# A change to a kernel

A Trainium2 kernel in raw Bass. Each change is traced through the code before it is run; then its result is given, and at the end why.

## The inputs

From the reference program:

~~~python
kernel_name = 'mk_seq_postln_d1_jaxref_r4_418f78'
~~~

The reference program's inputs, by name, type and shape:

~~~text
L0_attn_resid: float32 [2, 2048, 256]
L0_attn_W_Q: float32 [256, 16, 64]
L0_attn_W_K: float32 [256, 16, 64]
L0_attn_W_V: float32 [256, 16, 64]
L0_attn_W_out: float32 [64, 16, 256]
L0_attn_b_out: float32 [256]
L0_ffn_ln_gamma: float32 [256]
L0_ffn_ln_beta: float32 [256]
L0_ffn_fc1_q: int32 [256, 1024]
L0_ffn_fc1_scales: float32 [2, 1024]
L0_ffn_fc1_bias: float32 [1024]
L0_ffn_fc2_q: int32 [1024, 256]
L0_ffn_fc2_scales: float32 [8, 256]
L0_ffn_fc2_bias: float32 [256]
~~~

## The kernel

This version passes the check below. Parts that the changes do not touch are left out, as marked.

~~~python
from contextlib import ExitStack
import concourse.bass as bass
from concourse import mybir
F32 = mybir.dt.float32
F32R = mybir.dt.float32r
BF16 = mybir.dt.bfloat16
F16 = mybir.dt.float16
I32 = mybir.dt.int32
ALU = mybir.AluOpType
ACT = mybir.ActivationFunctionType
AX = mybir.AxisListType
P = 128
B, S, D = 2, 2048, 256
H, C = 16, 64
F, G = 1024, 128
DT = D // P
FT = F // P
PAIRS = H // 2
UNITS = B * PAIRS
ST = S // P
QB = 512
NQ = S // QB
NBLK = 2 * NQ
TPB = QB // P
# ... lines 25 to 35 left out
SCORE = 16.0
SHIFT = 5.545177444479562 * SCORE
TOKB = B * NQ
def block_of(n):
    return n % 2, n // 2
SLOTS = [(n, s) for n in range(NBLK) for s in range(2 * (block_of(n)[1] + 1))]
SLOT0 = [min(i for i, (m, _) in enumerate(SLOTS) if m == n) for n in range(NBLK)]
SLOTN = [max(i for i, (m, _) in enumerate(SLOTS) if m == n) for n in range(NBLK)]
NSLOT = len(SLOTS)
def chunks_of(n):
    q = block_of(n)[1]
    return [("chunk", n, t, c) for c in range(q + 1) for t in range(TPB)]
def chunk_width(n, t, c):
    return QB if c < block_of(n)[1] else P * (t + 1)
def slot_tiles(n, s):
    first = TPB * block_of(n)[1]
    keys = (2 * s, 2 * s + 1) if 2 * s < first else (first, first + 3) if 2 * s == first else (first + 1, first + 2)
    return [(i, k, max(0, k - first)) for i, k in enumerate(keys)]
def slot_cols(n, s):
    (_, _, f), (_, _, g) = slot_tiles(n, s)
    return slice(P * f, 2 * QB - P * g)
def tile_col(u, f, t):
    return P * t if u == 0 else QB + P * (t - f)
# ... lines 59 to 64 stand in the diff
cccscspcsptcs
cpposscscccs
ppcpcsccspogstgppcs
pspcscsccpcps
pcszspoccsvs
pptvccsscppcscs
sccspppcpscoccs
ccsppppsszptccps
sccsscpcps
cpcsccscppcscs
poccgsppstspccpps
sccpsscpcs
pspsvcpsps
pocssccppccscs
pccpscsgppss
pztgpppsppsppss
ppogssvspps
pccccscpcscspcs
cpscpscpcgttss
pgpppspspppss
oz
""".split()
MAXES = 4
Z_BANKS = 1
RINGS = 4
LANES = 3
Z_BUFS = 3
FIRST_W = 2
# ... lines 93 to 104 stand in the diff
    if m == 0:
        for k, p in enumerate(range(FIRST_W, PAIRS)):
            steps[k + 1].append(("w_peak", 0, p))
# ... lines 108 to 114 stand in the diff
    for k, unit in enumerate((X_PEAK_UNIT, X_PEAK_UNIT + 1)):
# ... lines 116 to 134 stand in the diff
    if m:
        steps[STORE_STEP].append(("store", m - 1))
    return steps
def pair_order(m):
    slots = [(m, i) for i in range(AHEAD_SLOTS, NSLOT)] + [(m + 1, i) for i in range(AHEAD_SLOTS)]
    queue = {
        "s": [("scores", n, i, u) for n, i in slots for u in range(2)],
        "p": [("products", m, i, u) for i in range(NSLOT) for u in range(2)],
        "c": [("chunk", m, *x[1:]) for x in ALL_CHUNKS[AHEAD_CHUNKS:]] + [("chunk", m + 1, *x[1:]) for x in ALL_CHUNKS[:AHEAD_CHUNKS]],
        "t": [("turn", m, n) for n in range(AHEAD_TURNS, NBLK)] + [("turn", m + 1, n) for n in range(AHEAD_TURNS)],
        "g": [("group", m, g) for g in range(AHEAD_GROUPS, GROUPS)] + [("group", m + 1, g) for g in range(AHEAD_GROUPS)],
        "v": [("values", m + 1, u) for u in range(NQ)],
        "o": [("outputs", m, n) for n in range(NBLK)],
        "z": [("out", m, q) for q in range(NQ)],
    }
    side = background(m)
    order = [x for i in range(AHEAD_SLOTS) for x in side[i]]
    for letter in "".join(PATTERN):
        x = queue[letter].pop(0)
        if x[1] < UNITS:
            order.append(x)
        if x[0] == "scores" and x[1] == m and x[3] == 1:
            order += side[x[2]]
    assert not any(queue.values())
    return order if m < UNITS - 1 else order + [("store", m)]
def first_order():
# ... lines 161 to 176 stand in the diff
    return {x: r for r, x in enumerate(counted)}
RING_AT = places(("chunk", "turn", "values", "group", "peaks", "scales"))
LANE_AT = places(("scores",))
def peaks_before(at):
    seen = ORDER[:ORDER.index(at)]
    return sum((x[0] in ("w_peak", "x_peak", "wo_peak")) + (x[0] == "x_peak" and x[3] == NQ - 1) for x in seen)
def lane_place(m, i, u):
    return LANE_AT[("scores", m, i, u)]
def attention(nc, shared, ident, z_T, z_stored, z_power, early_in, wo_split, xT, wqkv, zT_dram, wout):
    with ExitStack() as ctx:
        def sb(name, shape, dt=F32):
            return ctx.enter_context(nc.sbuf_tensor(name, shape, dt))
        def sem(name):
            return ctx.enter_context(nc.semaphore(name))
        ident_b = sb("ident_b", [P, P], BF16)
        mask_q = sb("mask_q", [P, QB], BF16)
# ... lines 193 to 199 left out
        x_raw = shared[0][:, :].rearrange("p (u d t) -> p u d t", u=NQ, d=DT)
        x_hi = sb("x_hi", [P, B, DT, S], F16)
        x_lo = sb("x_lo", [P, B, DT, S], F16)
        w_raw_first = shared[1][:, 0:FIRST_W * DT * 3 * P].rearrange("p (g d n) -> p g d n", g=FIRST_W, d=DT)
        w_raw_rest = sb("w_raw_rest", [P, PAIRS - FIRST_W, DT, 3 * P])
        w_hi = sb("w_hi", [P, PAIRS, DT, 3 * P], F16)
        w_lo = sb("w_lo", [P, PAIRS, DT, 3 * P], F16)
        v = sb("v", [P, 2, ST, 2, VS], F16)
        p_full = sb("p_full", [P, NP, 2 * QB])
        p_hi = sb("p_hi", [P, NP, 2 * QB], F16)
        p_lo = sb("p_lo", [P, NP, 2 * QB], F16)
        row_max = sb("row_max", [P, MAXES, TPB, NQ])
# ... lines 212 to 215 left out
        wo_raw = shared[0][:, 0:PAIRS * D].rearrange("p (g d) -> p g d", g=PAIRS)
        wo_parts = shared[1][:, :].bitcast(F16).rearrange("p (a g d) -> p a g d", a=2, g=PAIRS)
        wo_full = shared[0][:, PAIRS * D:2 * PAIRS * D].rearrange("p (g d) -> p g d", g=PAIRS)
# ... lines 219 to 221 left out
        wo_scale = sb("wo_scale", [P, PAIRS])
        x_peak = sb("x_peak", [P, NQ])
        peak = sb("peak", [P, PEAKS])
        top = sb("top", [PEAKS, 1])
        top_diag = sb("top_diag", [PEAKS, PEAKS])
        bound = sb("bound", [P, PEAKS])
        power = sb("power", [P, PEAKS], I32)
        scale = sb("scale", [P, PEAKS], I32)
        qk_power = sb("qk_power", [P, PAIRS])
        q_scale = sb("q_scale", [P, B, PAIRS])
        psum = ctx.enter_context(nc.psum_tensor("psum", [P, 8, QB], F32))
# ... lines 233 to 236 left out
        x_loaded, w_loaded = [sem(f"x_loaded{u}") for u in range(NQ)], [sem("w_loaded0"), sem("w_loaded1")]
        peaked, topped, scaled = sem("peaked"), sem("topped"), sem("scaled")
        x_hi_done, x_split = sem("x_hi_done"), sem("x_split")
        w_hi_done, w_split = sem("w_hi_done"), sem("w_split")
        x_full_done, w_full_done = sem("x_full_done"), sem("w_full_done")
        x_split_late, w_split_late = sem("x_split_late"), sem("w_split_late")
        hi_ready = sem("hi_ready")
        copied = [sem("copied0"), sem("copied1")]
        v_hi_ready, v_ready = sem("v_hi_ready"), sem("v_ready")
        lane_ready, lane_read = sem("lane_ready"), sem("lane_read")
        ring_ready, ring_read = sem("ring_ready"), sem("ring_read")
        neg_ready = sem("neg_ready")
        probs_split = sem("probs_split")
        slot_used = sem("slot_used")
        rcp_ready = sem("rcp_ready")
        z_done, z_hi_done, z_split = sem("z_done"), sem("z_hi_done"), sem("z_split")
        z_turned = [sem(f"z_turned{q}") for q in range(NQ)]
        wo_loaded, wo_hi_done = sem("wo_loaded"), sem("wo_hi_done")
        block = ctx.enter_context(nc.Block())
        SHIFT_ROWS = 6
        CONSTS = 13
        def reach(eng, semaphore, value):
# ... lines 259 to 267 stand in the diff
            return psum[:, LANE + a % LANES, :]
        def z_bank(at):
            return psum[:, Z + at % Z_BANKS, 0:TPB * VZ].rearrange("p (t w) -> p t w", t=TPB)
        @block.sync
        def _(sp):
            def load_w(p0, p1):
                dst = w_raw_rest if p0 else w_raw_first
                sp.dma_start(dst[:, :, :, :], wqkv[p0:p1, :, :, :].rearrange("g p d n -> p g d n")
                             ).then_inc(w_loaded[int(p0 > 0)], 16)
            def load_x(b, u):
                if b:
                    sp.wait_ge(x_split, NQ)
# ... lines 280 to 286 stand in the diff
                for h in range(2):
                    sp.sem_inc(passed, 1)
                    sp.wait_ge(hi_ready, at * 2 + h + 1)
                    sp.sem_inc(passed, 1)
                    src, other = slice(C * h, C * h + C), slice(C - C * h, 2 * C - C * h)
                    a = (qa if kind == "q" else ka)[src, h, cols]
# ... lines 293 to 299 stand in the diff
                sp.sem_inc(passed, 1)
                sp.wait_ge(z_split, m * NQ + q + 1)
                sp.sem_inc(passed, 1)
                sp.dma_start_transpose(z_T[:, q, :, :].rearrange("p a (t c) -> p (a t) c", t=TPB),
# ... lines 304 to 310 stand in the diff
                                 zT_dram[0].rearrange("p g a t -> p g (a t)")).then_inc(early_in, 16)
                for q in range(NQ):
                    sp.wait_ge(z_turned[q], 16 * m + 16)
                    sp.sem_inc(passed, 1)
                b, p = m // PAIRS, m % PAIRS
                sp.dma_start(zT_dram[b * NQ:b * NQ + NQ, :, p:p + 1, :, :].rearrange("q p g a t -> p q (g a t)"),
                             z_T[:, :, :, :].rearrange("p q a t -> p q (a t)")).then_inc(z_stored, 16)
            for what, m, *x in ORDER:
                if what == "load_w":
                    load_w(*x)
                if what == "load_x":
                    load_x(*x)
                if what == "group":
                    copy_group(m, *x)
                if what == "load_wo":
# ... lines 326 to 331 left out
        def _(pool):
# ... lines 333 to 344 left out
            nc.gpsimd.affine_select(out=mask_q[:, QB - P:QB], in_=mask_q[:, QB - P:QB], compare_op=ALU.is_ge, fill=NEG, base=0,
# ... lines 346 to 351 left out
            rows += [(kb[r:r + TPB, h, :], SCORE) for h, r in ((0, C), (1, 0))]
            pool.wait_ge(consts, CONSTS)
            for k, (dst, value) in enumerate(rows):
                if k:
                    pool.wait_ge(shift_rows, k)
                nc.gpsimd.memset(dst, value).then_inc(shift_rows, 1)
            pool.wait_ge(shift_rows, SHIFT_ROWS)
            def low_probs(m, i):
                at = m * NSLOT + i
                cols = slot_cols(*SLOTS[i])
                pool.wait_ge(lane_read, lane_place(m, i, 1) + 1)
                nc.gpsimd.tensor_tensor(p_lo[:, at % NP, cols], p_full[:, at % NP, cols], p_hi[:, at % NP, cols],
                                        ALU.subtract).then_inc(probs_split, 1)
            def low_z(m, q):
# ... lines 366 to 387 stand in the diff
                if what == "out":
                    low_z(m, *x)
                if what == "wo":
                    low_wo(*x)
# ... lines 392 to 418 stand in the diff
                for h in range(2):
                    rows = slice(C * h, C * h + C)
                    dst = (qa if kind == "q" else ka)[rows, h, QB * u:QB * u + QB]
                    if kind == "q":
                        last = nc.scalar.activation(dst, bank[rows, :], ACT.Copy,
                                                    scale=q_scale[rows, m // PAIRS, m % PAIRS:m % PAIRS + 1])
                    else:
                        last = nc.scalar.activation(dst, bank[rows, :], ACT.Copy)
                    last.then_inc(hi_ready, 1)
            def probs(m, i, u):
                at, a = m * NSLOT + i, lane_place(m, i, u)
                _, _, f = slot_tiles(*SLOTS[i])[u]
                to = slice(tile_col(u, f, f), tile_col(u, f, TPB))
                if u == 0:
                    reach(act, slot_used, at - NP + 1)
                act.wait_ge(lane_ready, a + 1)
                nc.scalar.activation(p_hi[:, at % NP, to], lane_bank(a)[:, P * f:QB], ACT.Exp, scale=1.0 / SCORE)
                nc.scalar.activation(p_full[:, at % NP, to], lane_bank(a)[:, P * f:QB], ACT.Exp,
                                     scale=1.0 / SCORE).then_inc(lane_read, 1)
            def high_z(m, q):
# ... lines 439 to 453 stand in the diff
                    group(m, *x)
                if what == "scores":
                    probs(m, *x)
                if what == "out":
                    high_z(m, *x)
                if what == "wo":
                    split_wo(*x)
        @block.vector
        def _(dve):
            def bank_of(r):
                return psum[:, RING + r % RINGS, :]
            def values(r, m, u):
                t = slice(TPB * u, TPB * u + TPB)
                full = bank_of(r).rearrange("p (t h c) -> p t h c", t=TPB, h=2)
                nc.vector.tensor_copy(v[:, m % 2, t, :, 0:C], full).then_inc(v_hi_ready, 1)
                dve.wait_ge(v_hi_ready, m * NQ + u + 1)
                nc.vector.tensor_tensor(v[:, m % 2, t, :, V_LO:VS], full, v[:, m % 2, t, :, 0:C],
                                        ALU.subtract).then_inc(ring_read, 1)
            def chunk(r, m, n, t, c):
                w = chunk_width(n, t, c)
                bank, most = bank_of(r)[:, 0:w], row_max[:, n % MAXES, t, c:c + 1]
                if c == block_of(n)[1]:
                    nc.vector.tensor_tensor_reduce(out=bank, in0=bank, in1=mask_q[:, QB - w:QB], scale=1.0, scalar=NEG,
                                                   op0=ALU.add, op1=ALU.max, accum_out=most).then_inc(ring_read, 1)
                else:
                    nc.vector.reduce_max(most, bank, AX.X).then_inc(ring_read, 1)
                if ("chunk", n, t, c) == chunks_of(n)[-1]:
                    dve.wait_ge(ring_read, r + 1)
                    nc.vector.tensor_reduce(neg_max[:, n % 2, :], row_max[:, n % MAXES, :, 0:block_of(n)[1] + 1],
                                            axis=AX.X, op=ALU.max, negate=True).then_inc(neg_ready, 1)
            def turn(r, m, n):
                h, q = block_of(n)
                r0 = C if h == 0 else 0
                if m == 0 and n == 0:
                    dve.wait_ge(shift_rows, SHIFT_ROWS)
                nc.vector.scalar_tensor_tensor(
                    out=qb[r0:r0 + TPB, h, QB * q:QB * q + QB].rearrange("r (t c) -> r t c", t=TPB),
# ... lines 491 to 497 stand in the diff
                    src, other = slice(C * h, C * h + C), slice(C - C * h, 2 * C - C * h)
                    if kind == "q":
                        last = nc.vector.scalar_tensor_tensor(
                            out=qa[other, h, cols], in0=bank_of(r)[src, :],
                            scalar=q_scale[src, m // PAIRS, m % PAIRS:m % PAIRS + 1], in1=qa[src, h, cols],
                            op0=ALU.mult, op1=ALU.subtract)
                    else:
                        last = nc.vector.tensor_tensor(kb[src, h, cols], bank_of(r)[src, :], ka[src, h, cols], ALU.subtract)
                last.then_inc(ring_read, 1)
            def outputs(m, n):
                h, q = block_of(n)
                at = m * NBLK + n
                dve.wait_ge(slot_used, m * NSLOT + SLOTN[n] + 1)
                z = z_bank(at)
                nc.vector.reciprocal(z_rcp[:, at % 2, :], z[:, :, C]).then_inc(rcp_ready, 1)
                dve.wait_ge(rcp_ready, at + 1)
                reach(dve, z_split, m * NQ + q - 1)
                nc.vector.tensor_tensor(z_pair[:, q % 2, :, C * h:C * h + C], z[:, :, 0:C],
                                        z_rcp[:, at % 2, :].unsqueeze(2).to_broadcast([P, TPB, C]), ALU.mult).then_inc(z_done, 1)
            def x_peaks(m, b, u):
                dve.wait_ge(x_loaded[u], 16 * b + 16)
                nc.vector.tensor_reduce(x_peak[:, u:u + 1], x_raw[:, u, :, :], axis=AX.XY, op=ALU.max,
                                        apply_absolute_value=True).then_inc(peaked, 1)
                if u == NQ - 1:
                    dve.wait_ge(peaked, peaks_before(("x_peak", m, b, u)) + 1)
                    nc.vector.reduce_max(peak[:, X_PEAK[b]:X_PEAK[b] + 1], x_peak[:, :], AX.X).then_inc(peaked, 1)
            def w_peaks(p):
                dve.wait_ge(w_loaded[int(p >= FIRST_W)], 16)
                nc.vector.tensor_reduce(peak[:, 1 + 3 * p:4 + 3 * p], w_raw(p).rearrange("p d (k n) -> p k d n", k=3),
                                        axis=AX.XY, op=ALU.max, apply_absolute_value=True).then_inc(peaked, 1)
            def wo_peaks(m, u):
                if u == 0:
                    dve.wait_ge(wo_loaded, 16)
                g0 = WO_PART * u
                nc.vector.tensor_reduce(peak[:, WO_PEAK + g0:WO_PEAK + g0 + WO_PART], wo_raw[:, g0:g0 + WO_PART, :], axis=AX.X,
# ... lines 533 to 538 left out
            def peaks(r, c0, c1):
                n = c1 - c0
                if c0 == 0:
# ... lines 542 to 544 left out
            def scales(r, c0, c1):
                step(nc.vector.tensor_scalar(bound[:, c0:c1], bank_of(r)[:, 0:c1 - c0], TINY, None, ALU.max))
                bits = bound[:, c0:c1].bitcast(I32)
                nc.vector.tensor_scalar(scale[:, c0:c1], bits, EXPONENT, EXPONENT, ALU.bitwise_and, ALU.bitwise_xor)
                step(nc.vector.tensor_scalar(power[:, c0:c1], bits, EXPONENT, None, ALU.bitwise_and))
                powers = power[:, :].bitcast(F32)
                w_powers = powers[:, 1:1 + 3 * PAIRS].rearrange("p (g k) -> p g k", k=3)
                if c0 == WO_PEAK:
                    step(nc.vector.tensor_tensor(wo_power[:, :], w_powers[:, :, 2], powers[:, c0:c1], ALU.mult))
                    step(nc.vector.reduce_max(wo_top[:, :], wo_power[:, :], AX.X))
                    step(nc.vector.tensor_scalar(wo_inverse[:, :], wo_top[:, :].bitcast(I32), EXPONENT, None, ALU.bitwise_xor))
                    nc.vector.tensor_scalar(wo_scale[:, :], w_powers[:, :, 2], wo_inverse[:, :].bitcast(F32), None, ALU.mult)
                    for b in range(B):
                        last = nc.vector.tensor_scalar(z_power[:, b:b + 1], powers[:, X_PEAK[b]:X_PEAK[b] + 1], wo_top[:, :],
                                                       0.125, ALU.mult, ALU.mult)
                    step(last)
                    dve.sem_inc(scaled, 1)
                    dve.sem_inc(ring_read, 1)
                    return
                batch, pairs = (1, slice(0, PAIRS)) if c0 == X_PEAK[1] else (0, slice(max(0, c0 - 1) // 3, (c1 - 1) // 3))
# ... lines 565 to 567 left out
                x_power = powers[:, X_PEAK[batch]:X_PEAK[batch] + 1]
                step(nc.vector.tensor_scalar(q_scale[:, batch, pairs], qk_power[:, pairs], x_power, x_power, ALU.mult, ALU.mult))
                dve.sem_inc(scaled, 1)
                dve.sem_inc(ring_read, 1)
            def split_x(b, u):
                dve.wait_ge(x_hi_done, b * NQ + u + 1)
                nc.vector.scalar_tensor_tensor(out=x_lo[:, b, :, QB * u:QB * u + QB], in0=x_raw[:, u, :, :],
                                               scalar=scale[:, X_PEAK[b]:X_PEAK[b] + 1].bitcast(F32),
                                               in1=x_hi[:, b, :, QB * u:QB * u + QB], op0=ALU.mult,
                                               op1=ALU.subtract).then_inc(x_split, 1)
            def split_w(p):
                for k in range(3):
                    cols, s = slice(P * k, P * k + P), 1 + 3 * p + k
                    dve.wait_ge(w_hi_done, 3 * p + k + 1)
                    last = nc.vector.scalar_tensor_tensor(out=w_lo[:, p, :, cols], in0=w_raw(p)[:, :, cols],
                                                          scalar=scale[:, s:s + 1].bitcast(F32), in1=w_hi[:, p, :, cols],
                                                          op0=ALU.mult, op1=ALU.subtract)
                last.then_inc(w_split, 1)
            for what, m, *x in ORDER:
# ... lines 587 to 589 left out
                if what == "chunk":
                    chunk(r, m, *x)
                if what == "turn":
                    turn(r, m, *x)
                if what == "values":
                    values(r, m, *x)
                if what == "group":
                    group(r, m, *x)
                if what == "outputs":
                    outputs(m, *x)
                if what == "wo_peak":
                    wo_peaks(m, *x)
                if what == "x_peak":
                    x_peaks(m, *x)
                if what == "w_peak":
                    w_peaks(*x)
                if what == "peaks":
# ... lines 607 to 615 stand in the diff
            def ring_bank(r):
# ... lines 617 to 623 stand in the diff
                    pe.wait_ge(*w_parts_ready(p))
                bank = ring_bank(r)
                cols, w = slice(QB * u, QB * u + QB), slice(P * "qk".index(kind), P * "qk".index(kind) + P)
                terms = [(a[:, p, d, w], c[:, b, d, cols]) for d in range(DT) for a, c in ((w_hi, x_hi), (w_hi, x_lo), (w_lo, x_hi))]
                for k, (lhsT, rhs) in enumerate(terms):
                    last = nc.tensor.matmul(bank, lhsT, rhs, start=(k == 0), stop=(k == len(terms) - 1))
                last.then_inc(ring_ready, 1)
            def values(r, m, u):
                b, p = m // PAIRS, m % PAIRS
                pe.wait_ge(*x_parts_ready(b, u))
                pe.wait_ge(*w_parts_ready(p))
                bank = ring_bank(r)
                w = slice(2 * P, 3 * P)
                for t in range(TPB):
                    cols = slice(QB * u + P * t, QB * u + P * t + P)
                    terms = [(a[:, b, d, cols], c[:, p, d, w]) for d in range(DT) for a, c in ((x_hi, w_hi), (x_hi, w_lo), (x_lo, w_hi))]
                    for k, (lhsT, rhs) in enumerate(terms):
                        last = nc.tensor.matmul(bank[:, P * t:P * t + P], lhsT, rhs, start=(k == 0), stop=(k == len(terms) - 1))
                last.then_inc(ring_ready, 1)
            def chunk(r, m, n, t, c):
                h, q = block_of(n)
# ... lines 645 to 651 stand in the diff
                bank = ring_bank(r)
                last = nc.tensor.matmul(bank[:, 0:w], qa[:, h, P * tile:P * tile + P], ka[:, h, QB * c:QB * c + w],
                                        start=True, stop=True)
                last.then_inc(ring_ready, 1)
            def turn(r, m, n):
                pe.wait_ge(neg_ready, m * NBLK + n + 1)
                nc.tensor.transpose(ring_bank(r)[0:TPB, 0:P], neg_max[:, n % 2, :], ident[:, :]).then_inc(ring_ready, 1)
            def peaks(r, m, c0, c1):
                pe.wait_ge(peaked, peaks_before(("peaks", m, c0, c1)))
                nc.tensor.transpose(ring_bank(r)[0:c1 - c0, 0:P], peak[:, c0:c1], ident[:, :]).then_inc(ring_ready, 1)
            def scales(r, m, c0, c1):
                pe.wait_ge(ring_read, RING_AT[("peaks", m, c0, c1)] + 1)
                nc.tensor.matmul(ring_bank(r)[:, 0:c1 - c0], ones[0:c1 - c0, :], top_diag[0:c1 - c0, 0:c1 - c0], start=True,
                                 stop=True).then_inc(ring_ready, 1)
            def scores(m, i, u):
# ... lines 667 to 671 left out
                cols = slice(QB * q + P * f, QB * q + QB)
                to = lane_bank(a)[:, P * f:QB]
                keys = slice(P * k, P * k + P)
                nc.tensor.matmul(to, ka[:, h, keys], qa[:, h, cols], start=True, stop=False)
                if s == 0 and u == 0:
                    pe.wait_ge(ring_read, RING_AT[("turn", m, n)] + 1)
                last = nc.tensor.matmul(to, kb[:, h, keys], qb[:, h, cols], start=False, stop=k < TPB * q)
# ... lines 679 to 681 left out
            def products(m, i, u):
# ... lines 683 to 685 left out
                if u == 0:
                    pe.wait_ge(probs_split, at + 1)
                    if i == 0:
                        pe.wait_ge(ring_read, RING_AT[("values", m, NQ - 1)] + 1)
                _, k, f = slot_tiles(n, s)[u]
                for t in range(f, TPB):
# ... lines 692 to 694 left out
                    cols = slice(tile_col(u, f, t), tile_col(u, f, t) + P)
                    last = (n, s, u) == last_slot_tile(n, t)
                    nc.tensor.matmul(z, p_hi[:, at % NP, cols], v[:, m % 2, k, h, 0:VZ], start=(k == 0 and t == 0),
                                     stop=False, skip_group_check=True)
                    nc.tensor.matmul(z[:, 0:C], p_hi[:, at % NP, cols], v[:, m % 2, k, h, V_LO:VS], start=False,
                                     stop=False, skip_group_check=True)
                    done = nc.tensor.matmul(z, p_lo[:, at % NP, cols], v[:, m % 2, k, h, 0:VZ],
# ... lines 702 to 705 left out
            for what, m, *x in ORDER:
                if (what, m, *x) in RING_AT:
                    r = RING_AT[(what, m, *x)]
                if what == "chunk":
                    chunk(r, m, *x)
                if what == "turn":
                    turn(r, m, *x)
                if what == "values":
                    values(r, m, *x)
                if what == "group":
                    group(r, m, *x)
# ... lines 717 to 720 left out
                if what == "scores":
                    scores(m, *x)
                if what == "products":
                    products(m, *x)
def feed_forward(nc, shared, identF, z_stored, z_power, early_in, wo_split, x, zT_dram, b_out, gamma, beta, q1, s1, b1, q2, s2, b2, out):
    with ExitStack() as ctx:
        def sb(name, shape, dt=F32):
            return ctx.enter_context(nc.sbuf_tensor(name, shape, dt))
        def sem(name):
            return ctx.enter_context(nc.semaphore(name))
        z_first = shared[0][:, :].bitcast(F16).rearrange("p (g a t) -> p g a t", g=PAIRS, a=2)
        z_rest = sb("z_rest", [P, 2, PAIRS, 2, QB], F16)
        z_bufs = [z_first, z_rest[:, 0], z_rest[:, 1]]
        wo_parts = shared[1][:, :].bitcast(F16).rearrange("p (a g d) -> p a g d", a=2, g=PAIRS)
        res = sb("res", [P, 2, TPB, D])
        w1_hi, w1_lo = sb("w1_hi", [P, DT, F], F32R), sb("w1_lo", [P, DT, F], F32R)
        w2_hi, w2_lo = sb("w2_hi", [P, FT, D], F32R), sb("w2_lo", [P, FT, D], F32R)
        w_full = sb("w_full", [P, DT * F])
        w2_full = w_full[:, :].rearrange("p (k d) -> p k d", k=FT)
        a_hi, a_lo = sb("a_hi", [P, FT, QB], F32R), sb("a_lo", [P, FT, QB], F32R)
        fulls = sb("fulls", [P, DT + 2, QB])
        hT, a_full = fulls[:, 0:DT, :], fulls[:, DT:DT + 2, :]
# ... lines 743 to 745 left out
        q1s = base[:, :, :, :].rearrange("p k t d -> p (k t d)").bitcast(I32).rearrange("p (k f) -> p k f", k=DT)
        s1s = sums_y[:, :, :, :].rearrange("p a t d -> p (a t d)").rearrange("p (k f) -> p k f", k=DT)
# ... lines 748 to 750 left out
        gam, bet, b1_s = sb("gam", [P, DT]), sb("bet", [P, DT]), sb("b1_s", [P, FT])
        xs = sb("xs", [P, 2, TPB, D])
        preload = sb("preload", [P, 1])
        hT_hi, hT_lo = sb("hT_hi", [P, DT, QB], F32R), sb("hT_lo", [P, DT, QB], F32R)
# ... lines 755 to 757 left out
        psum = ctx.enter_context(nc.psum_tensor("psum2", [P, 8, QB], F32))
# ... lines 759 to 777 left out
        W_STEPS = 3
        MLAG = 3
        @block.sync
        def _(sp):
            for started in (stored[0], stored[1]):
                sp.sem_inc(started, START)
            def load_z(i):
# ... lines 785 to 787 left out
                if i == NQ:
# ... lines 789 to 795 left out
            for k in range(DT):
# ... lines 797 to 830 left out
        def _(pool):
            pool.sem_inc(a_split, START)
            def step(i, k, more):
                for f in range(FT):
                    pool.wait_ge(act_ready, i * FT + f + 1 + START)
                    nc.gpsimd.tensor_tensor(a_lo[:, f, :], a_full[:, f % 2, :], a_hi[:, f, :].bitcast(F32),
                                            ALU.subtract).then_inc(a_split, 1)
            pool.wait_ge(w2_high, 1)
            nc.gpsimd.tensor_tensor(w2_lo[:, :, :], w2_full, w2_hi[:, :, :].bitcast(F32), ALU.subtract).then_inc(w2_low, 1)
            over_blocks(pool, step)
        @block.tensor
        def _(pe):
            for started in (fc1_ready, fc2_used):
                pe.sem_inc(started, START)
            def passes(psum_out, stationary, moving, first, last):
                for n, (a, b) in enumerate(((0, 0), (0, 1), (1, 0))):
# ... lines 847 to 849 left out
            def out_projection(i):
# ... lines 851 to 854 left out
                for g in range(PAIRS):
                    for t in range(TPB):
                        cols = slice(P * t, P * t + P)
                        last = passes(psum[:, WO + t // 2, D * (t % 2):D * (t % 2) + D], (z[:, g, 0, cols], z[:, g, 1, cols]),
                                      (wo_parts[:, 0, g, :], wo_parts[:, 1, g, :]), g == 0 and t % 2 == 0, g == PAIRS - 1)
                last.then_inc(wo_ready, 1)
            def turn(i):
                pe.wait_ge(norm_ready, i + 1)
                for d in range(DT):
# ... lines 864 to 866 left out
            def fc1(i, f):
                pe.wait_ge(act_ready, i * FT + max(0, f - 1) + START)
                cols = slice(P * f, P * f + P)
                for d in range(DT):
                    last = passes(psum[:, FC + f % 2, :], (w1_hi[:, d, cols], w1_lo[:, d, cols]), (hT_hi[:, d, :], hT_lo[:, d, :]),
                                  d == 0, d == DT - 1)
                last.then_inc(fc1_ready, 1)
            def fc2(i, f):
# ... lines 875 to 877 left out
                    pe.wait_ge(fc2_read, i + START)
                for t in range(TPB):
                    cols = slice(P * t, P * t + P)
                    last = passes(psum[:, ZO + t // 2, D * (t % 2):D * (t % 2) + D], (a_hi[:, f, cols], a_lo[:, f, cols]),
                                  (w2_hi[:, f, :], w2_lo[:, f, :]), f == 0 and t % 2 == 0, f == FT - 1)
                last.then_inc(fc2_used, 1)
            def step(i, k, more):
                pe.wait_ge(hT_ready, i + 1)
                for f in range(FT + MLAG):
                    if f < FT:
                        fc1(i, f)
                    if more and f == FT:
                        turn(i + 1)
                    if f >= MLAG:
# ... lines 892 to 898 stand in the diff
            turn(0)
            pe.wait_ge(w1_split, W_STEPS)
            over_blocks(pe, step)
        @block.scalar
        def _(act):
            act.sem_inc(act_ready, START)
            act.sem_inc(preloaded, START)
            def root(n):
                act.wait_ge(var_ready, n + 1)
                nc.scalar.activation(std[:, :], var_e[:, :], ACT.Sqrt).then_inc(std_ready, 1)
            def step(i, k, more):
                for f in range(FT):
                    act.wait_ge(fc1_ready, i * FT + f + 1 + START)
                    act.wait_ge(fc2_used, i * FT + START)
                    act.wait_ge(a_split, i * FT + max(0, f - 1) + START)
                    for dst in (a_hi[:, f, :], a_full[:, f % 2, :]):
                        last = nc.scalar.activation(dst, psum[:, FC + f % 2, :], ACT.Silu, bias=b1_s[:, f:f + 1])
                    last.then_inc(act_ready, 1)
                    if more and f in ROOTS_AT:
                        root(3 * i + 2 + ROOTS_AT.index(f))
# ... lines 919 to 928 left out
            nc.scalar.activation(w2_hi[:, :, :], w2_full, ACT.Copy).then_inc(w2_high, 1)
# ... lines 930 to 933 left out
        def _(dve):
# ... lines 935 to 943 left out
            def split(chain, full, hi, lo):
                chain.done(nc.vector.tensor_copy(hi, full))
                chain.done(nc.vector.tensor_tensor(lo, full, hi.bitcast(F32), ALU.subtract))
# ... lines 947 to 949 left out
            def normalise(chain, src, dst, n):
# ... lines 951 to 960 left out
                for t in range(TPB):
                    last = nc.vector.tensor_scalar(dst[:, t, :], src[:, t, :], mv[:, t, 0:1], rstd[:, t:t + 1],
                                                   ALU.subtract, ALU.mult)
                return last
            NORMS, LAST = 9, 3
            def to_norms(i, k, n):
# ... lines 967 to 970 left out
                b = i // NQ
# ... lines 972 to 981 left out
            def to_hT(i):
                dve.wait_ge(hT_ps, i + 1)
                for dst in (hT_hi, hT):
                    for d in range(DT):
                        last = nc.vector.tensor_scalar(dst[:, d, :], psum[:, HT + d, :], gam[:, d:d + 1], bet[:, d:d + 1],
# ... lines 987 to 989 left out
                nc.vector.tensor_tensor(hT_lo[:, :, :], hT[:, :, :], hT_hi[:, :, :].bitcast(F32), ALU.subtract).then_inc(hT_ready, 1)
# ... lines 991 to 1005 left out
            dve.wait_ge(q1_in, 16 * (1 + DT))
            chain = Chain(w1_split, 0)
            dequantise(chain, q1s, s1s)
            split(chain, w_full[:, :].rearrange("p (k n) -> p k n", k=DT), w1_hi[:, :, :], w1_lo[:, :, :])
# ... lines 1010 to 1017 left out
def build(nc, x, xT, wqkv, wout, b_out, gamma, beta, q1, s1, b1, q2, s2, b2, out):
    zT_dram = nc.dram_tensor("zT_dram", [TOKB, P, PAIRS, 2, QB], F16, kind="Internal").ap()
    with ExitStack() as ctx:
        shared = [ctx.enter_context(nc.sbuf_tensor(name, [P, n], F32)) for name, n in (("shared_z", PAIRS * QB), ("shared_w", PAIRS * D))]
        z_power = ctx.enter_context(nc.sbuf_tensor("z_power", [P, B], F32))
        ident = ctx.enter_context(nc.sbuf_tensor("ident", [P, P], F32))
        z_T = ctx.enter_context(nc.sbuf_tensor("z_T", [P, NQ, 2, QB], F16))
        z_stored = ctx.enter_context(nc.semaphore("z_stored"))
        early_in, wo_split = ctx.enter_context(nc.semaphore("early_in")), ctx.enter_context(nc.semaphore("wo_split"))
        attention(nc, shared, ident, z_T, z_stored, z_power, early_in, wo_split, xT, wqkv, zT_dram, wout)
        feed_forward(nc, shared, ident, z_stored, z_power, early_in, wo_split, x, zT_dram, b_out, gamma, beta, q1, s1, b1, q2, s2, b2, out)
def kernel(**inputs):
# ... lines 1030 to 1034 left out
    xT = x.reshape(B, S, DT, P).transpose(0, 3, 2, 1)
    w = np.stack([a["attn_W_Q"], a["attn_W_K"], a["attn_W_V"]]).reshape(3, DT, P, PAIRS, 2 * C)
    wqkv = w.transpose(3, 2, 1, 0, 4).reshape(PAIRS, P, DT, 3 * P)
    wout = a["attn_W_out"].reshape(C, PAIRS, 2, D).transpose(2, 0, 1, 3).reshape(P, PAIRS, D)
    arrays = {
        "x": x, "xT": xT, "wqkv": wqkv, "wout": wout, "b_out": a["attn_b_out"],
        "gamma": a["ffn_ln_gamma"].reshape(DT, P).T, "beta": a["ffn_ln_beta"].reshape(DT, P).T,
# ... lines 1042 to 1046 left out
    d = {n.removesuffix("_dram"): nc.dram_tensor(n, v.shape, mybir.dt.from_np(v.dtype), kind="ExternalInput").ap()
         for n, v in arrays.items()}
    out = nc.dram_tensor("out_dram", (B, S, D), F32, kind="ExternalOutput").ap()
# ... lines 1050 to 1052 left out
~~~

## The check

Each version is built for the chip and then run in the instruction-level simulator with its race detector on. The run must end, and the outputs must be finite and agree with the reference within bounds. A version can fail by a data race, a semaphore race, a deadlock, NaN or inf, wrong values, a read of memory that it has not written, or a refusal by the build. The simulator fills memory that was never written with NaN and refuses most reads of bytes that still belong to an earlier tile. The race detector takes semaphore waits and drains, with what follows from them, as order. Queue order serves between TensorE's matmuls and transposes, except in the row-tile case below; on another engine it does not order a compute instruction's write after an earlier compute instruction's read, whatever the distance. It also counts as data races, when nothing orders them, two engines on one PSUM bank and 32-partition quadrant, reads included; two matmuls from different row tiles of one tiling mode into one bank and quadrant; and two Pool instructions in which different Q7 cores both read or both write the same 16 partitions, the cores being counted from each operand's start partition. A wait on an engine's compute instruction covers its earlier compute instructions. Most reads of SBUF or PSUM bytes last written under another tensor's name are refused, padding included.

## Change 1, to the kernel above

~~~diff
--- before.py
+++ after.py
@@ -59,6 +59,7 @@
 def last_slot_tile(n, t):
     return max((n, s, i) for m, s in SLOTS if m == n for i, _, f in slot_tiles(n, s) if f <= t)
 GROUP_LIST = [("q", 0), ("q", 1), ("q", 2), ("k", 0), ("k", 1), ("k", 2), ("q", 3), ("k", 3)]
+FIRST_GROUPS = [(kind, u) for u in range(NQ) for kind in "qk"]
 GROUPS = len(GROUP_LIST)
 AHEAD_SLOTS, AHEAD_GROUPS, AHEAD_CHUNKS, AHEAD_TURNS = 2, 6, 12, 2
 PATTERN = """
@@ -93,12 +94,14 @@
 WO_PEAK = 1 + 3 * PAIRS + 1
 PEAKS = WO_PEAK + PAIRS
 X_PEAK = [0, WO_PEAK - 1]
-W_STEP = 14
-X_PEAK_UNIT, X_PEAK_STEPS, X_SPLIT_UNIT, X_SPLIT_STEPS = 1, [8, 22], 4, [10, 24]
-WO_PEAK_UNIT, WO_PEAK_STEPS, WO_SPLIT_UNIT, WO_SPLIT_STEP = 8, [10, 24], 11, 14
-CHAIN_STEPS = [20, 22]
+W_STEPS = [12, 22, 32]
+X_PEAK_UNIT, X_PEAK_STEPS, X_SPLIT_UNIT, X_SPLIT_STEPS = 1, [8, 22], 3, [12, 24]
+WO_PEAK_UNIT, WO_PEAK_STEPS, WO_SPLIT_UNIT, WO_SPLIT_STEPS = 8, [10, 24], 10, [10, 26]
+CHAIN_STEPS = [30, 32]
 WO_PART = PAIRS // 4
 STORE_STEP = 6
+def groups_of(m):
+    return GROUP_LIST if m else FIRST_GROUPS
 ALL_CHUNKS = [x for n in range(NBLK) for x in chunks_of(n)]
 def background(m):
     steps = [[] for _ in SLOTS]
@@ -108,7 +111,8 @@
         steps[8].append(("peaks", 0, 1 + 3 * FIRST_W, 1 + 3 * PAIRS))
         steps[9].append(("scales", 0, 1 + 3 * FIRST_W, 1 + 3 * PAIRS))
     if m + FIRST_W < PAIRS:
-        steps[W_STEP].append(("w", m, m + FIRST_W))
+        for k, i in enumerate(W_STEPS):
+            steps[i].append(("w_part", m, m + FIRST_W, k))
     if m == X_PEAK_UNIT:
         for u in range(NQ):
             steps[0].append(("load_x", m, 1, u))
@@ -116,19 +120,19 @@
         if m == unit:
             for u, i in enumerate(X_PEAK_STEPS):
                 steps[i].append(("x_peak", m, 1, 2 * k + u))
-    for k, unit in enumerate((X_SPLIT_UNIT, X_SPLIT_UNIT + 1)):
-        if m == unit:
-            for u, i in enumerate(X_SPLIT_STEPS):
-                steps[i].append(("x", m, 1, 2 * k + u))
+    if X_SPLIT_UNIT <= m < X_SPLIT_UNIT + NQ:
+        for d, i in enumerate(X_SPLIT_STEPS):
+            steps[i].append(("x_part", m, m - X_SPLIT_UNIT, d))
     if m == WO_PEAK_UNIT:
         steps[0].append(("load_wo", m))
     for k, unit in enumerate((WO_PEAK_UNIT, WO_PEAK_UNIT + 1)):
         if m == unit:
             for u, i in enumerate(WO_PEAK_STEPS):
                 steps[i].append(("wo_peak", m, 2 * k + u))
-    if WO_SPLIT_UNIT <= m < WO_SPLIT_UNIT + PAIRS // WO_PART:
-        steps[WO_SPLIT_STEP].append(("wo", m, m - WO_SPLIT_UNIT))
-    for unit, c0, c1 in ((X_PEAK_UNIT + 2, X_PEAK[1], X_PEAK[1] + 1), (WO_PEAK_UNIT + 2, WO_PEAK, PEAKS)):
+    if WO_SPLIT_UNIT <= m < WO_SPLIT_UNIT + PAIRS // 2:
+        for k, i in enumerate(WO_SPLIT_STEPS):
+            steps[i].append(("wo", m, 2 * (m - WO_SPLIT_UNIT) + k))
+    for unit, c0, c1 in ((X_PEAK_UNIT + 1, X_PEAK[1], X_PEAK[1] + 1), (WO_PEAK_UNIT + 1, WO_PEAK, PEAKS)):
         if m == unit:
             steps[CHAIN_STEPS[0]].append(("peaks", m, c0, c1))
             steps[CHAIN_STEPS[1]].append(("scales", m, c0, c1))
@@ -161,16 +165,14 @@
     order = [("load_w", 0, 0, FIRST_W)] + [("load_x", 0, 0, u) for u in range(NQ)] + [("load_w", 0, FIRST_W, PAIRS)]
     order += [("w_peak", 0, p) for p in range(FIRST_W)] + [("x_peak", 0, 0, u) for u in range(NQ)]
     order += [("peaks", 0, 0, 1 + 3 * FIRST_W), ("scales", 0, 0, 1 + 3 * FIRST_W), ("w", 0, 0)]
-    groups = list(range(AHEAD_GROUPS))
-    for u in range(NQ):
-        order += [("x", 0, 0, u), ("values", 0, u)]
-        while groups and (GROUP_LIST[groups[0]][1] <= u or u == NQ - 1):
-            order.append(("group", 0, groups.pop(0)))
-    order.append(("w", 0, 1))
-    for x in ALL_CHUNKS[:AHEAD_CHUNKS]:
-        order.append(("chunk", 0, *x[1:]))
-        order += [("turn", 0, n) for n in range(AHEAD_TURNS) if x == chunks_of(n + 1)[1]]
-    return order + [("scores", 0, i, u) for i in range(AHEAD_SLOTS) for u in range(2)]
+    order += [("x", 0, 0, u) for u in range(NQ)]
+    chunks = [("chunk", 0, *x[1:]) for x in ALL_CHUNKS[:AHEAD_CHUNKS]]
+    groups = [("group", 0, g) for g in range(AHEAD_GROUPS)]
+    values = [("values", 0, u) for u in range(NQ)]
+    scores = [("scores", 0, i, u) for i in range(AHEAD_SLOTS) for u in range(2)]
+    order += groups[0:4] + chunks[0:4] + [values[0]] + chunks[4:6] + [("turn", 0, 0)] + chunks[6:8] + [groups[4], ("turn", 0, 1)]
+    order += scores[0:2] + [groups[5]] + scores[2:4] + [values[1]] + chunks[8:10] + [values[2]] + chunks[10:12] + [values[3], ("w", 0, 1)]
+    return order
 ORDER = first_order() + [x for m in range(UNITS) for x in pair_order(m)]
 def places(kinds):
     counted = [x for x in ORDER if x[0] in kinds]
@@ -259,9 +261,9 @@
             if value > 0:
                 eng.wait_ge(semaphore, value)
         def x_parts_ready(b, u):
-            return (x_split_late, u + 1) if b else (x_split, u + 1)
+            return (x_split_late, DT * u + DT) if b else (x_split, u + 1)
         def w_parts_ready(p):
-            return (w_split, p + 1) if p < FIRST_W else (w_split_late, p - FIRST_W + 1)
+            return (w_split, p + 1) if p < FIRST_W else (w_split_late, 3 * (p - FIRST_W) + 3)
         def w_raw(p):
             return w_raw_first[:, p, :, :] if p < FIRST_W else w_raw_rest[:, p - FIRST_W, :, :]
         def lane_bank(a):
@@ -280,7 +282,7 @@
                 sp.dma_start(x_raw[:, u, :, :],
                              xT[b:b + 1, :, :, QB * u:QB * u + QB].rearrange("b p d s -> (b p) d s")).then_inc(x_loaded[u], 16)
             def copy_group(m, g):
-                kind, u = GROUP_LIST[g]
+                kind, u = groups_of(m)[g]
                 cols = slice(QB * u, QB * u + QB)
                 at = m * GROUPS + g
                 reach(sp, copied[at % 2], 32 * (at // 2))
@@ -293,7 +295,7 @@
                     dst = qb[src, h, cols] if kind == "q" else ka[other, h, cols]
                     sp.dma_start(dst, a).then_inc(copied[at % 2], 16)
             def load_wo(m):
-                sp.wait_ge(x_split_late, NQ)
+                sp.wait_ge(x_split_late, NQ * DT)
                 sp.dma_start(wo_raw, wout).then_inc(wo_loaded, 16)
             def turn_outputs(m, q):
                 reach(sp, z_stored, 16 * m)
@@ -304,7 +306,7 @@
                                        z_parts[:, q % 2, :, :, :].rearrange("p a t c -> p (a t c)")).then_inc(z_turned[q], 16)
             def store(m):
                 if m == UNITS - 1:
-                    sp.wait_ge(wo_split, PAIRS // WO_PART)
+                    sp.wait_ge(wo_split, PAIRS)
                     sp.sem_inc(passed, 1)
                     sp.wait_ge(z_stored, 16 * PAIRS)
                     sp.dma_start(shared[0][:, :].bitcast(F16).rearrange("p (g t) -> p g t", g=PAIRS),
@@ -366,22 +368,23 @@
                 pool.wait_ge(z_hi_done, m * NQ + q + 1)
                 nc.gpsimd.tensor_tensor(z_parts[:, q % 2, 1, :, :], z_pair[:, q % 2, :, :], z_parts[:, q % 2, 0, :, :],
                                         ALU.subtract).then_inc(z_split, 1)
-            def low_wo(u):
-                g = slice(WO_PART * u, WO_PART * u + WO_PART)
-                pool.wait_ge(wo_hi_done, u + 1)
+            def low_wo(g):
+                pool.wait_ge(wo_hi_done, g + 1)
                 nc.gpsimd.tensor_tensor(wo_parts[:, 1, g, :], wo_full[:, g, :], wo_parts[:, 0, g, :], ALU.subtract).then_inc(wo_split, 1)
-            def low_x(b, u):
+            def low_x(u, d):
                 cols = slice(QB * u, QB * u + QB)
-                pool.wait_ge(x_full_done, u + 1)
-                nc.gpsimd.tensor_tensor(x_lo[:, b, :, cols], x_raw[:, u, :, :], x_hi[:, b, :, cols],
+                pool.wait_ge(x_full_done, DT * u + d + 1)
+                nc.gpsimd.tensor_tensor(x_lo[:, 1, d, cols], x_raw[:, u, d, :], x_hi[:, 1, d, cols],
                                         ALU.subtract).then_inc(x_split_late, 1)
-            def low_w(p):
-                pool.wait_ge(w_full_done, 3 * (p - FIRST_W) + 3)
-                nc.gpsimd.tensor_tensor(w_lo[:, p, :, :], w_raw(p), w_hi[:, p, :, :], ALU.subtract).then_inc(w_split_late, 1)
+            def low_w(p, k):
+                cols = slice(P * k, P * k + P)
+                pool.wait_ge(w_full_done, 3 * (p - FIRST_W) + k + 1)
+                nc.gpsimd.tensor_tensor(w_lo[:, p, :, cols], w_raw(p)[:, :, cols], w_hi[:, p, :, cols],
+                                        ALU.subtract).then_inc(w_split_late, 1)
             for what, m, *x in ORDER:
-                if what == "x" and x[0] == 1:
+                if what == "x_part":
                     low_x(*x)
-                if what == "w" and x[0] >= FIRST_W:
+                if what == "w_part":
                     low_w(*x)
                 if what == "scores" and x[1] == 1:
                     low_probs(m, x[0])
@@ -392,27 +395,29 @@
         @block.scalar
         def _(act):
             def split_x(b, u):
-                act.wait_ge(scaled, 1 if b == 0 else 3)
+                act.wait_ge(scaled, 1)
                 nc.scalar.activation(x_hi[:, b, :, QB * u:QB * u + QB], x_raw[:, u, :, :], ACT.Copy,
                                      scale=scale[:, X_PEAK[b]:X_PEAK[b] + 1].bitcast(F32)).then_inc(x_hi_done, 1)
-                if b:
-                    act.wait_ge(x_hi_done, b * NQ + u + 1)
-                    nc.scalar.activation(x_raw[:, u, :, :], x_raw[:, u, :, :], ACT.Copy,
-                                         scale=scale[:, X_PEAK[b]:X_PEAK[b] + 1].bitcast(F32)).then_inc(x_full_done, 1)
+            def split_x_part(u, d):
+                act.wait_ge(scaled, 3)
+                s = scale[:, X_PEAK[1]:X_PEAK[1] + 1].bitcast(F32)
+                nc.scalar.activation(x_hi[:, 1, d, QB * u:QB * u + QB], x_raw[:, u, d, :], ACT.Copy, scale=s).then_inc(x_hi_done, 1)
+                act.wait_ge(x_hi_done, NQ + DT * u + d + 1)
+                nc.scalar.activation(x_raw[:, u, d, :], x_raw[:, u, d, :], ACT.Copy, scale=s).then_inc(x_full_done, 1)
             def split_w(p):
-                act.wait_ge(scaled, 1 if p < FIRST_W else 2)
+                act.wait_ge(scaled, 1)
                 for k in range(3):
                     cols, s = slice(P * k, P * k + P), 1 + 3 * p + k
                     nc.scalar.activation(w_hi[:, p, :, cols], w_raw(p)[:, :, cols], ACT.Copy,
                                          scale=scale[:, s:s + 1].bitcast(F32)).then_inc(w_hi_done, 1)
-                if p >= FIRST_W:
-                    act.wait_ge(w_hi_done, 3 * p + 3)
-                    for k in range(3):
-                        cols, s = slice(P * k, P * k + P), 1 + 3 * p + k
-                        nc.scalar.activation(w_raw(p)[:, :, cols], w_raw(p)[:, :, cols], ACT.Copy,
-                                             scale=scale[:, s:s + 1].bitcast(F32)).then_inc(w_full_done, 1)
+            def split_w_part(p, k):
+                act.wait_ge(scaled, 2)
+                cols, s = slice(P * k, P * k + P), scale[:, 1 + 3 * p + k:2 + 3 * p + k].bitcast(F32)
+                nc.scalar.activation(w_hi[:, p, :, cols], w_raw(p)[:, :, cols], ACT.Copy, scale=s).then_inc(w_hi_done, 1)
+                act.wait_ge(w_hi_done, 3 * p + k + 1)
+                nc.scalar.activation(w_raw(p)[:, :, cols], w_raw(p)[:, :, cols], ACT.Copy, scale=s).then_inc(w_full_done, 1)
             def group(m, g):
-                kind, u = GROUP_LIST[g]
+                kind, u = groups_of(m)[g]
                 r = RING_AT[("group", m, g)]
                 act.wait_ge(ring_ready, r + 1)
                 bank = psum[:, RING + r % RINGS, :]
@@ -439,15 +444,18 @@
                 reach(act, z_turned[(q + 2) % NQ], 16 * (m + q // 2))
                 act.wait_ge(z_done, m * NBLK + 2 * q + 2)
                 nc.scalar.activation(z_parts[:, q % 2, 0, :, :], z_pair[:, q % 2, :, :], ACT.Copy).then_inc(z_hi_done, 1)
-            def split_wo(u):
+            def split_wo(g):
                 act.wait_ge(scaled, 4)
-                for dst in (wo_parts[:, 0], wo_full):
-                    for g in range(WO_PART * u, WO_PART * u + WO_PART):
-                        last = nc.scalar.activation(dst[:, g, :], wo_raw[:, g, :], ACT.Copy, scale=wo_scale[:, g:g + 1])
+                for dst in (wo_parts[:, 0, g, :], wo_full[:, g, :]):
+                    last = nc.scalar.activation(dst, wo_raw[:, g, :], ACT.Copy, scale=wo_scale[:, g:g + 1])
                 last.then_inc(wo_hi_done, 1)
             for what, m, *x in ORDER:
                 if what == "x":
                     split_x(*x)
+                if what == "x_part":
+                    split_x_part(*x)
+                if what == "w_part":
+                    split_w_part(*x)
                 if what == "w":
                     split_w(*x)
                 if what == "group":
@@ -491,7 +499,7 @@
                     in0=bank_of(r)[0:TPB, 0:P].unsqueeze(1).to_broadcast([TPB, TPB, P]), scalar=SHIFT,
                     in1=row_sel[:, :, :], op0=ALU.add, op1=ALU.mult).then_inc(ring_read, 1)
             def group(r, m, g):
-                kind, u = GROUP_LIST[g]
+                kind, u = groups_of(m)[g]
                 cols = slice(QB * u, QB * u + QB)
                 for h in range(2):
                     dve.wait_ge(hi_ready, (m * GROUPS + g) * 2 + h + 1)
@@ -607,9 +615,9 @@
                     peaks(r, *x)
                 if what == "scales":
                     scales(r, *x)
-                if what == "x" and x[0] == 0:
+                if what == "x":
                     split_x(*x)
-                if what == "w" and x[0] < FIRST_W:
+                if what == "w":
                     split_w(*x)
         @block.tensor
         def _(pe):
@@ -617,7 +625,7 @@
                 reach(pe, ring_read, r - RINGS + 1)
                 return psum[:, RING + r % RINGS, :]
             def group(r, m, g):
-                kind, u = GROUP_LIST[g]
+                kind, u = groups_of(m)[g]
                 b, p = m // PAIRS, m % PAIRS
                 pe.wait_ge(*x_parts_ready(b, u))
                 if g == 0:
@@ -645,7 +653,7 @@
                 w = chunk_width(n, t, c)
                 tile = TPB * q + t
                 if t == 0 and h == 0:
-                    g = max(GROUP_LIST.index(("q", q)), GROUP_LIST.index(("k", c)))
+                    g = max(groups_of(m).index(("q", q)), groups_of(m).index(("k", c)))
                     pe.wait_ge(ring_read, RING_AT[("group", m, g)] + 1)
                     for at in (m * GROUPS + g - 1, m * GROUPS + g):
                         pe.wait_ge(copied[at % 2], 32 * (at // 2 + 1))
@@ -892,7 +900,7 @@
                         fc2(i, f - MLAG)
                 if more == 2:
                     out_projection(i + 2)
-            pe.wait_ge(wo_split, PAIRS // WO_PART)
+            pe.wait_ge(wo_split, PAIRS)
             pe.wait_ge(early_in, 16)
             out_projection(0)
             out_projection(1)
~~~

### Trace

1. Hunks, in order.
 - `FIRST_GROUPS`: order q0,k0,q1,k1,q2,k2,q3,k3 for unit 0, selected by `groups_of`.
 - Constants: `W_STEPS`, earlier x and wo units, `CHAIN_STEPS = [30, 32]`.
 - `background`: `w_part` (3 per pair), `x_part` (per u and d), `wo` per single g, chains one unit earlier.
 - `first_order`: all x splits first, then groups, chunks, values, turns and scores interleaved. Ring and lane places are recomputed from it.
 - `x_parts_ready`, `w_parts_ready`: thresholds for `x_split_late`, `w_split_late`.
 - SP: `copy_group` lookup, `load_wo` waits `NQ * DT`, `store` waits `wo_split` for `PAIRS`.
 - Pool: `low_wo(g)`, `low_x(u, d)`, `low_w(p, k)`.
 - ACT: `split_x_part`, `split_w_part`, `split_wo(g)`.
 - DVE: the filters on x and w go; group lookup.
 - PE: group lookup, the chunk's g, the final `wo_split` wait.

2. Does the name `W_STEPS` clash? `feed_forward` has its own `W_STEPS = 3`, a local used by `pe.wait_ge(w1_split, W_STEPS)`. `background` reads the module list. No clash.

3. Does unit 0 hold consistent group sets? `AHEAD_GROUPS` is 6: `FIRST_GROUPS[0:6]` is q0,k0,q1,k1,q2,k2, the same set as `GROUP_LIST[0:6]`. Entries 6 and 7 are q3,k3 in both, so the pattern's later `g` letters mean the same data. ACT, DVE, SP and PE all call `groups_of(m)`, and `chunk` gets its own m, so unit 1's chunks traced inside unit 0 use `GROUP_LIST`.

4. Do the chunks wait for the right groups? Blocks are (h, q): n=0 is (0,0), n=1 (1,0), n=2 (0,1).
 Chunk n=0, t=0, c=0: g = max(0,1) = 1; waits ring_read past group 1, `copied[0] >= 32`, `copied[1] >= 32`. That covers q0 and k0.
 n=2, c=0 (chunks 8 to 11): g = max(2,1) = 2; waits at=1, `copied[1] >= 32`, and at=2, `copied[0] >= 64`. Good. n=2, c=1: g = max(2,3) = 3. n=6, c=3: g = 7.
 Lower groups are covered because `reach(sp, copied[at % 2], 32 * (at // 2))` makes each parity cumulative, and DVE counts ring_read in ring order. h=1 blocks follow the h=0 block on the PE queue and read columns already waited for.

5. The new first order, run by hand. Ring places: peaks 0, scales 1, groups 0 to 3 at 2 to 5, chunks 0 to 3 at 6 to 9, values 0 at 10, chunks 4,5 at 11,12, turn 0 at 13, chunks 6,7 at 14,15, group 4 at 16, turn 1 at 17, group 5 at 18, values 1 at 19, chunks 8,9 at 20,21, values 2 at 22, chunks 10,11 at 23,24, values 3 at 25.
 PE group 0 needs `x_split >= 1` and `w_split >= 1` under `if g == 0`. DVE splits w 0 and then x 0 to 3 before group 0, so both arrive. Group k1 (u=1) waits `x_split >= 2`, and q2 waits 3.

6. Is there a cycle among PE, ACT, DVE and SP? Each walks the same ORDER.
 PE turn 0 waits `neg_ready >= 1`, set by DVE after chunk 3, earlier in DVE's order. Turn 1 waits 2, set after chunk 7, also earlier.
 PE scores (0,0,0) waits `RING_AT[("turn", m, n)] + 1` = 14: DVE's turn 0, which waits `shift_rows` from Pool's opening memsets; these wait on nothing of the new order in the printed lines.
 ACT reaches probs (0,0,0) and (0,0,1) before group 5, and PE issues those scores before group 5. DVE's group 5 waits `hi_ready >= 12`, needing ACT past these probs, which need DVE's turn 0 and, through PE's turn 1, its chunk 7. Both are earlier. SP's copies only wait hi_ready and its own copies. The fourth score reuses lane 0 of 3, freed by the first probs on ACT. No cycle.

7. Do buffers survive the new interleave? `neg_max[:, 0, :]` is rewritten at n=2's last chunk, and only four of its eight are ahead; turn 0 is at ring 13, long before, and DVE's turn needs PE's transpose. `neg_max[:, 1, :]` is rewritten at n=3, after turn 1. row_max has four slots for blocks 0 to 2.
 Products (0,0) wait ring_read past values (0,3) at 25, and come after `first_order`. `v_hi_ready` waits u+1, still in order 0 to 3.
 Scores reads qa, qb, ka, kb. Slot 0 takes key tiles 0 and 3, slot 1 takes 1 and 2: all in k0, waited for by chunk 0 on the same PE queue. kb's constant rows are ordered by DVE's `shift_rows` wait at turn 0.

8. Ring bank access: ACT and DVE share a group's bank, but DVE waits hi_ready per h before reading that half's 64 partitions; ACT then reads the other half, other quadrants. The Trainium skill's PSUM page states a collision per bank and 32-partition quadrant. Moving groups does not break this. PE reuse waits `ring_read, r - RINGS + 1`, still place based.
 DVE's mask_q read in chunk 0: the order of Pool's mask fill to DVE lies in omitted lines. In the passing order the chunks also preceded DVE's turn 0, and DVE's peaks code already runs before both orders' first chunk.

9. w parts. Unit m, pair p=m+2, steps 12, 22, 32 of 40. `scaled >= 2` comes from DVE's scales at step 9 of unit 0. w_hi_done: pairs 0 and 1 give 6, so (2,0) waits 7, (2,2) waits 9, (7,2) waits 24; ACT increments in that order. The in-place overwrite of `w_raw(p)[:, :, cols]` waits on `w_hi_done, 3 * p + k + 1`, completion of the read. DVE's w_peak reads precede scaled 2. Pool waits w_full_done 1 for (2,0), 18 for (7,2). PE needs `w_split_late >= 3` for p=2, 18 for p=7. Pair p is first used by values of unit p issued in unit p-1, after production in unit p-2. No late producer.
 ("w",0,1) now ends `first_order`; unit 1's groups and values come afterwards and wait `w_split >= 2` at group 0 or in values.

10. x parts. load_x at unit 1 waits `x_split >= 4`. Peaks: unit 1 steps 8, 22 and unit 2 steps 8, 22; chain in unit 2 at steps 30 and 32, so `peaks_before` includes all of them. scaled 3 arrives there; parts run units 3 to 6, steps 12, 24. x_hi_done: (0,0) waits 5, (3,1) waits 12. x_full_done 1 to 8. Pool raises x_split_late to 8; `x_parts_ready(1, 3)` asks 2*3+2 = 8; unit 8's values and its first six groups are issued in unit 7. `load_wo` at unit 8 waits 8. All reads of x_raw by Pool, and through x_full_done the ACT writes, are then done.

11. wo parts. Peaks in units 8 and 9 at steps 10, 24, chain in unit 9 at 30, 32, giving scaled 4; splits in units 10 to 13, g = 0 to 7. `wo_parts` lies over w_raw_first and `wo_full` over x_raw's upper half. ACT's writes follow scaled 4, which follows wo_loaded, which follows x_split_late 8, so no old reader remains. Each g increments wo_hi_done once on the second activation; a wait covers the first. Pool raises wo_split to 8; SP's store and PE both wait `PAIRS` = 8. A remaining 4 would have been early, but both printed waits are changed.

12. Operands: the Pool instructions read SBUF only, start at partition 0 (the GPSIMD page of the Trainium skill gives core k its own 16 partitions), and use subtract as before. ACT's scale in the x and w parts is a [P, 1] column bitcast to F32. Dispatch tuples fit: ("w_part", m, p, k) gives (p, k), ("x_part", m, u, d) gives (u, d), ("wo", m, g) gives (g). No buffers grow.

13. Weighing: no fault was found. The riskiest access is PE's unit-0 chunk reading ka and qa under the new group order; `g = max(groups_of(m).index(("q", q)), groups_of(m).index(("k", c)))` with the two copied waits closes it. The in-place rescales are closed by their w_hi_done and x_hi_done waits. The remaining doubt lies in omitted lines around the constants. The forecast is a pass.

Verdict before the run: it passes the check (chance of passing: 87 in 100).

### Result

The version passed the check. It also gave the right result on a Trainium2 chip.

## Why change 1 passed

A near version deadlocked:

~~~text
DeadlockException: Deadlock detected!
simulate(): machine quiescent with 50 timeline(s) still parked — deadlock:
  core 0 I-113: parked on SemWait { wait: SyncWait { sync_type: semaphore, id: 123, ant_name: Some("hi_ready"), wait_mode: sem_ge_imm, wait_value: Some(13), wait_reg: None }, receive_overhead_ns: 0 }
  core 0 I-13555: parked on SemWait { wait: SyncWait { sync_type: semaphore, id: 131, ant_name: Some("ring_read"), wait_mode: sem_ge_imm, wait_value: Some(44), wait_reg: None }, receive_overhead_ns: 29 }
[cut]
~~~

From that version to this one:

~~~diff
--- before.py
+++ after.py
@@ -95,5 +95,5 @@
 PEAKS = WO_PEAK + PAIRS
 X_PEAK = [0, WO_PEAK - 1]
-W_STEPS = [6, 18, 30]
+W_STEPS = [12, 22, 32]
 X_PEAK_UNIT, X_PEAK_STEPS, X_SPLIT_UNIT, X_SPLIT_STEPS = 1, [8, 22], 3, [12, 24]
 WO_PEAK_UNIT, WO_PEAK_STEPS, WO_SPLIT_UNIT, WO_SPLIT_STEPS = 8, [10, 24], 10, [10, 26]
~~~

The riskiest place is in unit 0. `split_w_part` makes ACT wait on `act.wait_ge(scaled, 2)`, and the second increment of `scaled` comes from DVE's `scales` at step 9, after `peaks` at step 8. `W_STEPS = [12, 22, 32]` puts the first w part at step 12, later in ORDER than those scales.

With `[6, 18, 30]` ACT meets that wait at step 6. The first PATTERN letters, counted from slot 2, finish slot 6's scores just before `pog`. Unit 0's group 6 therefore follows the step-6 work and precedes step 9. ACT, stopped on `scaled`, never issues group 6's activations. DVE needs `hi_ready` at 6 * 2 + 0 + 1 = 13 before it can go on to `scales`.

The message shows a wait on `hi_ready` 13. It does not name the engine; DVE's `group` and SP's `copy_group` both wait for that value. A PE wait is the likely owner of `ring_read` 44, since DVE cannot finish group 6. ACT's own parked line is cut, so that end of the cycle is read from the code: only `W_STEPS` differs, and ACT meets `act.wait_ge(scaled, 2)` before group 6.

The deciding rule comes from the code: each engine walks ORDER in sequence, so a wait must not precede work its producer needs. The passing version ran correctly in the simulator and on the chip. The near version on a chip: not run.

The trace in hindsight. Step 9 holds the deciding numbers, "steps 12, 22, 32 of 40" and "DVE's scales at step 9 of unit 0", and the recount agrees. It does not compare 12 with 9, nor ask what happens if ACT waits before that point.

Step 6 tests a cycle only over the new first order. Step 13 therefore names the group order as riskiest, while the near version broke at the position of the w part.

Step 7's `shift_rows` and step 8's `mask_q` rest partly on left-out lines. The pass settles those doubts for the simulator.

To carry over. When work is moved to another step of a shared in-order schedule, compare each of its semaphore waits with the step of the producer, and check what the producer's engine needs from the waiting engine in between.
